# A change to a kernel

A Trainium2 kernel in raw Bass. Each change is traced through the code before it is run; then its result is given, and at the end why.

## The inputs

From the reference program:

~~~python
kernel_name = 'mk_gnn_preln_d4_gnn_r16_55f4eb'
~~~

The reference program's inputs, by name, type and shape:

~~~text
x: float32 [6250, 128]
src: int32 [200000]
dst: int32 [200000]
L0_gnn_W: float32 [128, 128]
L0_gnn_b: float32 [128]
L1_gnn_W: float32 [128, 128]
L1_gnn_b: float32 [128]
L2_gnn_W_in: float32 [128, 128]
L2_gnn_b_in: float32 [128]
L2_gnn_W_out: float32 [128, 128]
L2_gnn_b_out: float32 [128]
L2_gnn_w_ih: float32 [384, 256]
L2_gnn_w_hh: float32 [384, 128]
L2_gnn_b_ih: float32 [384]
L2_gnn_b_hh: float32 [384]
L3_gnn_W1: float32 [128, 128]
L3_gnn_a1_src: float32 [4, 32]
L3_gnn_a1_dst: float32 [4, 32]
L3_gnn_b1: float32 [128]
L3_gnn_g1: float32 [128]
L3_gnn_beta1: float32 [128]
L3_gnn_W2: float32 [128, 128]
L3_gnn_a2_src: float32 [4, 32]
L3_gnn_a2_dst: float32 [4, 32]
L3_gnn_b2: float32 [128]
L3_gnn_g2: float32 [128]
L3_gnn_beta2: float32 [128]
~~~

## The kernel

This version passes the check below. Parts that the changes do not touch are left out, as marked.

~~~python
import concourse.bass as bass
from concourse import mybir
from contextlib import ExitStack
def gnn_kernel(nc, a, out):
    f32, bf16, f32r = mybir.dt.float32, mybir.dt.bfloat16, mybir.dt.float32r
    i32, u32, i16, u16 = mybir.dt.int32, mybir.dt.uint32, mybir.dt.int16, mybir.dt.uint16
    ALU, ACT, AX = mybir.AluOpType, mybir.ActivationFunctionType, mybir.AxisListType
    ds = bass.ds
    P = 128
    N, D = a["x"].shape
    E = a["src"].shape[0]
    NB = -(-N // P)
    NP = NB * P
    TAIL = N - (NB - 1) * P
    H, FH = a["L3_gnn_a1_src"].shape
    EPS = 1e-5
    SLOPE = 0.2
    SPLIT = 3
    HALF = 2
    RW = D + 2 * H
    SW = D + H
# ... lines 22 to 26 left out
    PER_BANK = 3
# ... lines 28 to 30 left out
    assert RT % 2 == 0
    NCH = RT // 2
    CK = 2 * P
    MID = OT // 2
    STAIR = OT + 24
    GR = -(-NCH // 2)
    PB = 7
    NPB = NB // PB
    assert PB * NPB == NB
    SLOTS = GR * NPB
    SHARE = 10
    LW = 2 * P
    KEYS = OVR * P
    SORT = 1 << 18
    SC = SORT // P
    EP = 125
    EC = E // EP
    assert EP * EC == E
    BT = 32
    BATCHES = -(-E // (P * BT))
# ... lines 51 to 56 stand in the diff
    NCB = NB // CB
    NO_ROW = TILES * P
    def dram(name, shape, dt):
        return nc.dram_tensor(name, shape, dt, kind="Internal").ap()
    key_d = dram("keys", [KEYS], i32)
    src_d = dram("sources", [KEYS], i32)
    list_d = dram("edge_rows", [OVR + 1, LW], f32)
    count_d = dram("counts", [NCH, P, NB * CK], bf16)
    x2_d = dram("node_parts", [NP, HALF * D], f32)
    reset_d = dram("segment_resets", [OVR, P], f32)
    plane_d = dram("score_planes", [4 * OT, P, 2, P], f32)
    place_d = dram("segment_places", [P, OVR], bf16)
    other_d = dram("gather_rows", [P, TILES], u32)
    group_d = dram("group_resets", [H, OVR + 2], f32)
    xs_d = dram("x_spill", [P, NB * D], f32)
    scr_d = [dram(f"sort_scratch{t}", [SORT], f32) for t in range(2)]
    table_d = [dram(f"table{k}", [NP, RW], f32) for k in range(2)]
    bias_d = dram("segment_terms", [OVR * P + NP, H], f32)
    rows_d = dram("degree_rows", [2, 2, NP], f32)
    sums_d = dram("segment_sums", [TILES * P + 1, RW], f32)
    ctx = ExitStack()
    with ctx:
# ... lines 79 to 84 left out
        arena = sb("arena", [P, 40064], f32)
# ... lines 86 to 88 left out
        def AR(lo, n):
            return arena[:, lo:lo + n]
# ... lines 91 to 94 left out
        AT = AR(25088, 6400)
        O3 = AR(36864, OT * 192).bitcast(bf16).rearrange("p (q t f) -> p q t f", t=SPLIT, f=D)
# ... lines 97 to 136 left out
        source = list_rows[:, :, 0:P]
# ... lines 138 to 147 left out
        PARTS = ((0, 24), (24, NB))
        HALVED = (((0, 12), (12, 24)), ((24, 36), (36, NB)))
        CO = [c for c in range(NCH) if c > MID] + [c for c in range(MID + 1)]
        GW = 4
        GROUPS = -(-NB // GW)
        inv_wide = [AR(1024 * t, 1024).rearrange("p (k n) -> p k n", k=2) for t in range(2)]
        has_wide = rounded("has_wide", [P, 2, 512], 34688)
        degree_rows = AR(39360, 2 * P)[0:2 * NB]
        aT = [AR(2048 + 1024 * t, 1024).rearrange("p (k n) -> p k n", k=2) for t in range(2)]
        rz = [AR(4096 + 1024 * t, 1024).rearrange("p (k n) -> p k n", k=2) for t in range(2)]
        normed_rows = AT[:, 0:NP].rearrange("p (b f) -> p b f", f=D)
        norm_work = AR(35712, CB * D).rearrange("p (b f) -> p b f", f=D)
        hT0 = [AR(36608 + 384 * t, 384) for t in range(3)]
        hT, nn, gt, new = ([AR(6144 + 1024 * v + 512 * t, 512) for t in range(2)] for v in range(4))
        TAB = AR(13056, NB * RW).rearrange("p (b f) -> p b f", f=RW)
        ring = [AR(4352 * t, 4352).rearrange("p (g r) -> p g r", r=RW) for t in range(RING)]
        onehot = AR(19720, BT * P).rearrange("p (g d) -> p g d", d=P)
        out_rows = AR(23816, 4352).rearrange("p (g r) -> p g r", r=RW)
        PA = 31
# ... lines 167 to 172 stand in the diff
        PARTED = [slice(b, min(b + 7, hi)) for lo, hi in ((0, PA), (PA, NB)) for b in range(lo, hi, 7)]
        def parted(blk):
            home = blk.start >= PA
            return parts3[home][:, blk.start - PA * home:blk.stop - PA * home, :, :]
        raw, seg_max, weight = (AR(32520 + P * t, P) for t in range(3))
        lined = AR(32904, P)
        chunk_terms = AR(34320, H * P)
        chunk_resets = AR(34832, P)
        chunk_planes = AR(34960, H * P).rearrange("p (h e) -> p h e", h=H)
        plane_in = [AR(35848 + 260 * t, 260) for t in range(2)]
        first_al = AR(40000, OT * H).rearrange("p (q h) -> p q h", h=H)
        hT3 = [AR(6664 + 384 * t, 384) for t in range(3)]
        first_term = AR(19720, OT * RW).rearrange("p (q f) -> p q f", f=RW)
        own = AR(0, NB * RW).rearrange("p (b f) -> p b f", f=RW)
        far_part = AR(8432, OT * (RW + 1)).rearrange("p (q f) -> p q f", f=RW + 1)
        group_max = AR(28168, OVR)[0:H]
        ACC = AR(20216, NB * (RW + 1)).rearrange("p (b f) -> p b f", f=RW + 1)
        far_hot = AR(26932, LOW * P).rearrange("p (s n) -> p s n", n=P)
        UA = AR(26932, NP).rearrange("p (b f) -> p b f", f=D)
# ... lines 192 to 275 left out
        source_in = [vec[:, 2 * t:2 * t + 2, :].bitcast(bf16) for t in range(2)]
        block_at = shift[:, :].bitcast(bf16).rearrange("p (t e) -> p t e", t=2)
        third_source = hot_at
# ... lines 279 to 281 left out
        PS = ctx.enter_context(nc.psum_tensor("PS", [P, 8, 512], f32))
# ... lines 283 to 285 left out
        for name in ["edges_loaded", "vec_loaded", "x_loaded", "const_ready",
# ... lines 287 to 297 left out
                     "table_ready", "table_stored", "bias_set", "first_rows", "chunk_in", "chunk_done", "plane_stored", "scores_lined", "rows_in_0", "rows_in_1",
# ... lines 299 to 301 left out
                     "pick_hot", "pick_used", "rows_picked", "far_clear", "far_in0", "far_in1", "far_turned", "group_done", "far_back",
# ... lines 303 to 308 left out
        def need(eng, name, value):
            if not (isinstance(value, int) and value <= 0):
                eng.wait_ge(s[name], value)
# ... lines 312 to 354 left out
        GPB = -(-BT // PER_BANK)
# ... lines 356 to 358 left out
        PIECES = ((0, 12), (12, 24), (24, BT))
# ... lines 360 to 365 left out
        HALVES = (range(0, 4), range(4, NCB))
        def blocks_of(i):
            return slice(CB * HALVES[i][0], CB * HALVES[i][-1] + CB)
        def chunk_of(g):
            return min(PER_BANK * g + PER_BANK - 1, NB - 1) // CB
        def last_group(c):
            return (CB * c + CB - 1) // GW
        def projected(g):
            return [u for u in range(XG) if last_group(chunk_of(u)) + 3 == g]
        STORED = ((0, 8), (8, 11), (11, XG))
        PER_LAYER = 16 * len(STORED) + 16
        def stored(j):
            return PER_LAYER * j + 16 * len(STORED)
        def due(c, lag):
            def at(g):
                return min(chunk_of(min(g + (lag > 1), XG - 1)) + lag, NCB)
            return [g for g in range(XG) if at(g) == c]
        LOW_HOT = 12
        def low_sums(c):
# ... lines 385 to 401 stand in the diff
        @block.sync
        def _(sp):
            sp.dma_start(dst_i, a["dst"].rearrange("(p j) -> p j", p=EP)).then_inc(s["edges_loaded"], 16)
            sp.dma_start(next_key[0:EP - 1, :], a["dst"].rearrange("(p j) -> p j", p=EP)[1:EP, 0:2])\
              .then_inc(s["edges_loaded"], 16)
            sp.wait_ge(s["pad_ready"], 9)
            sp.dma_start(key_d[E:KEYS].rearrange("(p j) -> p j", p=112), pad_k).then_inc(s["pad_stored"], 16)
            sp.dma_start(src_d[E:KEYS].rearrange("(p j) -> p j", p=112), pad_s).then_inc(s["pad_stored"], 16)
            sp.dma_start(list_d[0:1, :], pad_row).then_inc(s["list_stored"], 16)
            sp.dma_start(X[:, 0:NB - 1, :], a["x"][0:(NB - 1) * P, :].rearrange("(b p) f -> p b f", p=P))\
              .then_inc(s["x_loaded"], 16)
            sp.dma_start(X[0:TAIL, NB - 1, :], a["x"][(NB - 1) * P:N, :]).then_inc(s["x_loaded"], 16)
            sp.wait_ge(s["listed"], 1)
            sp.wait_ge(s["pad_stored"], 32)
            sp.dma_start(kchunk, key_d.rearrange("(q p e) -> p q e", p=P, e=P)).then_inc(s["chunk_loaded"], 16)
            sp.dma_start(schunk, src_d.rearrange("(q p e) -> p q e", p=P, e=P)).then_inc(s["chunk_loaded"], 16)
            for n, name in enumerate(vec_names):
                sp.dma_start(vec[:, n, :], a[name].partition_broadcast(P)).then_inc(s["vec_loaded"], 16)
            for k, name in enumerate(col_names):
# ... lines 421 to 460 left out
            for k in range(3):
                for m in range(SLOTS):
# ... lines 463 to 469 left out
                    if k == 0 and 14 <= m < 14 + H:
                        for x in range(4):
                            sp.dma_start(plane_d.rearrange("(q x) (h t) c e -> x h t q c e", x=4, h=H)[x, m - 14, :, :, 0, :],
                                         same[BT * x:BT * x + BT, :, :]).then_inc(s["segs_stored"], 16)
# ... lines 474 to 512 left out
            def store_table(j, x):
                lo, hi = (min(PER_BANK * u, NB) for u in STORED[x])
                sp.wait_ge(s["table_ready"], XG * j + STORED[x][1])
                sp.dma_start(table_d[j][P * lo:P * hi, :].rearrange("(b p) f -> p b f", p=P), TAB[:, lo:hi, :])\
                  .then_inc(s["table_stored"], 16)
            for j in range(2):
# ... lines 519 to 522 left out
                    sp.dma_start(xs_d, X[:, :, :].rearrange("p b f -> p (b f)")).then_inc(s["x_moved"], 16)
                store_table(j, 2)
                if j == 0:
                    sp.wait_ge(s["segs_stored"], 16 * (4 + 4 * H))
                    sp.dma_start(places, place_d).then_inc(s["segs_loaded"], 16)
                    sp.dma_start(other, other_d).then_inc(s["segs_loaded"], 16)
                sp.wait_ge(s["bias_set"], 16 * NB * (j + 1))
                def load_chunk(q):
                    need(sp, "chunk_done", OT * j + q)
                    sp.dma_start(chunk_terms, bias_d[P * q * P:P * (q + 1) * P, :].rearrange("(t e) h -> t (e h)", e=P))\
                      .then_inc(s["chunk_in"], 16)
                    sp.dma_start(chunk_resets, reset_d[P * q:P * (q + 1), :]).then_inc(s["chunk_in"], 16)
                def store_chunk(q):
                    sp.wait_ge(s["chunk_done"], OT * j + q + 1)
                    for x in range(4):
                        sp.dma_start(plane_d[4 * q + x, :, 1, :].rearrange("(h t) e -> t h e", h=H),
                                     chunk_planes[BT * x:BT * x + BT, :, :]).then_inc(s["plane_stored"], 16)
                def terms(k):
                    n = BATCHES * j + k
                    need(sp, "logits", n - 1)
# ... lines 543 to 561 stand in the diff
                terms(0)
                terms(1)
                for k in range(BATCHES):
                    n = BATCHES * j + k
                    by_tile = sums_d[BT * k * P:BT * (k + 1) * P, :].rearrange("(t e) w -> e t w", e=P)
                    sp.wait_ge(s["tops_in"], n + 1)
                    if k == BATCHES - 1:
                        for lo, hi in PIECES[:-1]:
                            sp.wait_ge(s["sums_taken"], GPB * n + hi // PER_BANK)
                            sp.dma_start(by_tile[:, lo:hi, :], out_rows[:, lo:hi, :]).then_inc(s[f"sums_stored{n % 2}"], 16)
                    sp.wait_ge(s["sums_taken"], GPB * (n + 1))
                    sp.dma_start(far[BT * k % P:BT * k % P + BT, BT * k // P, :], out_rows[0:1, :, :])\
                      .then_inc(s[f"far_in{n % 2}"], 16)
                    lo = PIECES[-1][0] if k == BATCHES - 1 else 0
                    sp.dma_start(by_tile[:, lo:BT, :], out_rows[:, lo:BT, :]).then_inc(s[f"sums_stored{n % 2}"], 16)
                    if k % 4 == 0 and k // 4 + 1 < OT and k + 4 < BATCHES:
                        load_chunk(k // 4 + 1)
                    if k % 4 == 1 and k // 4 + 1 < OT and k + 3 < BATCHES:
                        store_chunk(k // 4 + 1)
                    if k + 2 < BATCHES:
                        terms(k + 2)
                    if k + 3 < BATCHES:
                        sources(k + 3)
                    if k == BATCHES - 2:
                        sp.dma_start(group_reset, group_d).then_inc(s["group_in"], 16)
                        sp.wait_ge(s["rows_picked"], picked_ahead(j, BATCHES))
                        sp.dma_start(TAB, table_d[j].rearrange("(b p) f -> p b f", p=P)).then_inc(s["table_stored"], 16)
            sp.wait_ge(s["rows_picked"], picked_ahead(1, BATCHES))
# ... lines 590 to 598 left out
        def _(pool):
# ... lines 600 to 605 left out
            g_.memset(pad_row[:, 0:P], float(NO_KEY)).then_inc(s["pad_ready"], 1)
            g_.memset(bias_fill, FAR).then_inc(s["pad_ready"], 1)
            g_.memset(no_sums[:, 0:SW], 0.0).then_inc(s["pad_ready"], 1)
            g_.memset(no_sums[:, SW:RW], FAR).then_inc(s["pad_ready"], 1)
# ... lines 610 to 756 left out
            for q in range(OT):
                g_.indirect_dma_start(out=O2[:, q, :, :].bitcast(f32).rearrange("p t f -> p (t f)"), out_offset=None, in_=x2_d[:, :],
                                      in_offset=bass.IndirectOffsetOnAxis(ap=first_idx[:, q:q + 1], axis=0))\
                  .then_inc(s["far_rows"], 16)
            pool.wait_ge(s["fills_stored"], 144)
            for j in range(2):
                for b in range(NB):
                    if b % PER_BANK == 0:
                        pool.wait_ge(s["table_ready"], XG * j + b // PER_BANK + 1)
                    g_.indirect_dma_start(out=bias_d[:, :],
                                          out_offset=bass.IndirectOffsetOnAxis(ap=bias_idx[:, b:b + 1], axis=0),
                                          in_=TAB[:, b, SW:RW], in_offset=None).then_inc(s["bias_set"], 16)
                pool.wait_ge(s["table_stored"], stored(j))
                for q in range(OT):
                    g_.indirect_dma_start(out=first_term[:, q, :], out_offset=None, in_=table_d[j][:, :],
                                          in_offset=bass.IndirectOffsetOnAxis(ap=first_idx[:, q:q + 1], axis=0))\
                      .then_inc(s["first_rows"], 16)
                if j == 0:
                    pool.wait_ge(s["segs_loaded"], 32)
                for k in range(BATCHES):
# ... lines 777 to 782 stand in the diff
                            pool.wait_ge(s["pick_used"], picked_ahead(j, k - 1) + PAUSES.index(i) + 1)
                        g_.indirect_dma_start(out=ring[n % RING][:, i, :], out_offset=None, in_=table_d[j][:, :],
                                              in_offset=bass.IndirectOffsetOnAxis(ap=other[:, t:t + 1], axis=0))\
                          .then_inc(s[f"rows_in_{n % RING}"], 16)
                for b in range(2):
                    pool.wait_ge(s[f"sums_stored{b}"], 16 * stores(j, b))
                    pool.wait_ge(s[f"far_in{b}"], 16 * done_batches(j, b))
                for b in range(NB):
                    g_.indirect_dma_start(out=own[:, b, :], out_offset=None, in_=sums_d[:, :],
                                          in_offset=bass.IndirectOffsetOnAxis(ap=sum_idx[:, OT + b:OT + b + 1], axis=0))\
                      .then_inc(s[f"own_in{int(b // CB in HALVES[1])}"], 16)
        @block.scalar
        def _(act):
            c_ = nc.scalar
            def turn_keys(j):
                act.wait_ge(s["tr_rows"], j + 1)
                if j >= 2:
                    act.wait_ge(s["cmp_ready"], 8 * (j - 1))
                c_.activation(keysT[j % 2].rearrange("p x r -> p (x r)"), PS[:, 6 + j % 2, 0:P].bitcast(bf16), ACT.Copy)\
                  .then_inc(s["keys_turned"], 1)
            turn_keys(0)
            for j in range(RT):
                for g in range(8):
# ... lines 806 to 809 left out
                    at = 16 * (m % 16)
                    c_.activation(AB[c % 2][:, :, at:at + 16].rearrange("p s (k r) -> p s k r", k=2),
# ... lines 812 to 967 left out
            for j in range(2):
                act.wait_ge(s["table_ready"], XG * (j + 1))
                act.wait_ge(s["x_moved"], 16)
                for blk in PARTED:
                    c_.activation(parted(blk)[:, :, 0, :], TAB[:, blk, 0:SW], ACT.Copy).then_inc(s["part_hi"], 1)
# ... lines 973 to 976 left out
                def take_sums(n):
# ... lines 978 to 980 left out
                    for g in range(0, BT, PER_BANK):
                        m = GPB * n + g // PER_BANK
                        width = min(PER_BANK, BT - g)
                        act.wait_ge(s["seg_sums"], m + 1)
                        c_.activation(out_rows[:, g:g + width, 0:SW],
                                      PS[:, 4 + m % 2, 0:width * SW].rearrange("p (t f) -> p t f", f=SW), ACT.Copy)\
                          .then_inc(s["sums_taken"], 1)
                for k in range(BATCHES):
# ... lines 989 to 991 left out
                    act.wait_ge(s[f"rows_in_{n % RING}"], 16 * rows_through(n))
                    need(act, "rows_picked", picked_ahead(j, k + 1))
                    need(act, "scores_turned", n)
                    c_.activation(lined.rearrange("p (h g) -> p g h", h=H), ring[n % RING][:, :, D:SW], ACT.Copy)\
# ... lines 996 to 1002 left out
                    c_.activation(ring[n % RING][:, :, D:SW], PS[:, 2, 0:H * BT].rearrange("p (h t) -> p t h", h=H), ACT.Copy)\
# ... lines 1004 to 1008 left out
                    c_.activation(out_rows[:, :, SW:RW], PS[:, 1, 0:H * BT].rearrange("p (h t) -> p t h", h=H), ACT.Copy)\
# ... lines 1010 to 1017 left out
                for i in range(2):
                    act.wait_ge(s["top_logit"], 2 * j + i + 1)
                    part = tops[:, :, blocks_of(i), :]
                    c_.activation(part, part, ACT.Exp).then_inc(s["top_weight"], 1)
# ... lines 1022 to 1038 left out
        def _(pe):
# ... lines 1040 to 1053 left out
            def turn(j, slot, ring):
                pe.wait_ge(s["picked"], j + 1)
                need(pe, "keys_turned", j - 1)
                at = PS[:, 6 + slot, 0:P].bitcast(bf16)
                t_.transpose(at[:, 0:P], kb[slot], ident16[:, :])
                t_.transpose(at[:, P:2 * P], grow[ring][:, P + 64:LW].bitcast(bf16), ident16[:, :]).then_inc(s["tr_rows"], 1)
# ... lines 1060 to 1094 left out
            def tables_behind(t):
# ... lines 1096 to 1100 left out
                if t == 3:
                    pe.wait_ge(s["turn_src"], 2)
                    pe.wait_ge(s["segs_ready"], 1)
                    for q in range(OT):
                        last = t_.transpose(PSf[:, 2048 + q * P:2048 + (q + 1) * P], source[:, q, :], ident[:, :])
# ... lines 1106 to 1147 left out
            def stair(k, t, tile):
                pe.wait_ge(s["stair_hot"], STAIR * k + t + 1)
                need(pe, "stair_added", STAIR * k + t - 3)
                for part in range(SPLIT):
                    last = t_.matmul(PS[:, 4 + t % 4, 0:CK], O3[:, ds(tile, 1), part, :].rearrange("p o f -> p (o f)"), hots[t % 4],
                                     start=(part == 0), stop=(part == SPLIT - 1))
# ... lines 1154 to 1162 left out
            def aggregate(k, own, weight=None):
                if k == 0:
                    pe.wait_ge(s["vec_loaded"], 16 * WEIGHTS)
                for m in range(SLOTS):
                    g, p = m // NPB, m % NPB
                    piece_rows(k, m, own)
                    if k == 0:
                        for t, at in ((2, 11), (3, 14), (4, 17), (5, 20)):
                            if m == at:
# ... lines 1172 to 1195 left out
            for m, (v, c, s_) in enumerate(LOADS):
# ... lines 1197 to 1205 left out
                for h in range(2):
# ... lines 1207 to 1210 left out
                    for b in range(lo, hi, 4):
# ... lines 1212 to 1215 left out
                        for t in range(HALF):
                            row = O2[:, j, t, :] if j < OT else X2[:, j - OT, t, :]
                            last = t_.matmul(PS[:, bank, 0:w * P].rearrange("p (s l) -> p s l", l=P), row,
# ... lines 1219 to 1229 left out
            def cell_gates(g):
# ... lines 1231 to 1235 left out
                for at, lo, alone in ((7, 2 * D, True), (4, 0, False), (5, D, False)):
                    t_.matmul(PS[:, at, 0:w], whh[:, lo:lo + D], h1, start=True, stop=alone)
                pe.wait_ge(s[f"cell_in{g % 2}"], 64 * (g // 2 + 1))
                for x, at in enumerate((4, 5, 6)):
                    t_.matmul(PS[:, at, 0:w], gate_bias[x], has_wide[:, g % 2, 0:w], start=(at == 6), stop=False)
                for k in range(2):
                    pe.wait_ge(s["gru_aT"], 2 * g + k + 1)
                    for at, lo in ((4, 0), (6, 2 * D), (5, D)):
                        last = t_.matmul(PS[:, at, 0:w], wih[:, k, lo:lo + D], aT[g % 2][:, k, 0:w], start=False,
# ... lines 1245 to 1311 left out
            def turn_scores(n):
                pe.wait_ge(s["scores_lined"], n + 1)
                need(pe, "scores_taken", n)
                t_.transpose(PS[:, 0, 0:P], lined, ident[:, :]).then_inc(s["scores_turned"], 1)
            def turn_weights(n):
                pe.wait_ge(s["weights"], n + 1)
                need(pe, "weighed", 4 * n)
                need(pe, "tops_in", n)
                t_.transpose(PS[:, 2, 0:P], weight, ident[:, :]).then_inc(s["weights_turned"], 1)
                t_.transpose(PS[:, 1, 0:P], seg_max, ident[:, :]).then_inc(s["tops_turned"], 1)
            def segment_sums(n):
                for g in range(BT):
                    m = GPB * n + g // PER_BANK
                    if g % PER_BANK == 0:
                        need(pe, "sums_taken", m - 1)
                    if g % 8 == 0:
                        pe.wait_ge(s["hot_ready"], 4 * n + g // 8 + 1)
                        pe.wait_ge(s["weighed"], 4 * n + g // 8 + 1)
                    last = t_.matmul(sums_bank(n, g), onehot[:, g, :], ring[n % RING][:, g, 0:SW], start=True, stop=True)
# ... lines 1331 to 1344 stand in the diff
                for b in range(2):
                    pe.wait_ge(s[f"far_in{b}"], 16 * done_batches(j, b))
                for q in range(OT):
                    last = t_.transpose(PSf[0:H, q * P:(q + 1) * P], far[:, q, SW:RW], ident[:, :])
                last.then_inc(s["far_turned"], 1)
                pe.wait_ge(s["group_done"], j + 1)
                for q in range(OT):
                    last = t_.transpose(PS[:, 4, q * H:(q + 1) * H], group_max[:, q * P:(q + 1) * P], ident[0:H, 0:H])
                last.then_inc(s["far_back"], 1)
                pe.wait_ge(s["far_ready"], j + 1)
                for t in range(LOW):
                    if t % 16 == 0:
                        pe.load(low_regs, low_qi[0:1, t:t + 16])
                        tiles = [pe.snap(r, min_val=0, max_val=OT - 1) for r in low_regs]
                    c = t // PER_BANK
                    if t % LOW_HOT == 0:
                        pe.wait_ge(s["low_hot"], -(-LOW // LOW_HOT) * j + t // LOW_HOT + 1)
                    if t < NB:
                        if t % PER_BANK == 0 and c >= 7:
                            pe.wait_ge(s[f"low_copied{(c - 7) % 2}"], low_copied(j, c - 7))
                        at = PS[:, c % 7, t % PER_BANK * (RW + 1):(t % PER_BANK + 1) * (RW + 1)]
                    else:
                        if t == NB:
                            for x in range(2):
                                pe.wait_ge(s[f"low_copied{x}"], low_copied(j, XG - 1 - (XG - 1 - x) % 2))
                        need(pe, "low_added", (OT - 1) * j + t - NB - 6 if t - NB >= 7 else (OT - 1) * j)
                        at = PS[:, (t - NB) % 7, 0:RW + 1]
                    last = t_.matmul(at, far_hot[:, t, :], far_part[:, ds(tiles[t % 16], 1), :].rearrange("p o f -> p (o f)"),
                                     start=True, stop=True)
                    if t >= NB - 1 or t % PER_BANK == PER_BANK - 1:
                        last.then_inc(s["low_sums"], 1)
            def column_sums(view, name, j):
                for c in range(NCB):
                    pe.wait_ge(s[name], NCB * j + c + 1)
                    lo, hi = CB * c, min(CB * c + CB, NB - 1)
                    for b in range(lo, hi, 4):
                        w = min(4, hi - b)
                        t_.matmul(PS[:, 7, 0:w * D], ones[:, :], view[:, b:b + w, :].rearrange("p b f -> p (b f)"),
                                  start=(b == 0), stop=False)
                t_.matmul(PS[:, 7, 0:D], ones[0:TAIL, :], view[0:TAIL, NB - 1, :], start=False, stop=True)\
                  .then_inc(s["bn_sum"], 1)
            pe.wait_ge(s["vec_loaded"], 16 * WEIGHTS)
# ... lines 1387 to 1392 stand in the diff
                        segment_sums(n - 1)
                    turn_scores(n)
                    if 0 < k < BATCHES - 1:
                        segment_sums(n - 1)
                    turn_weights(n)
                    if k + 1 < BATCHES:
                        pick_rows(j, k + 1)
                segment_sums(BATCHES * (j + 1) - 1)
                far_groups(j)
                column_sums(UA, "added", j)
                column_sums(UB, "bn_squared", j)
        @block.vector
        def _(dve):
            v_ = nc.vector
            chained = [0]
            def link(ins):
                chained[0] += 1
                ins.then_inc(s["dve_chain"], 1)
                dve.wait_ge(s["dve_chain"], chained[0])
# ... lines 1412 to 1451 left out
            link(v_.tensor_tensor(first_lo, iota_row[:, :].unsqueeze(1).broadcast_to([P, OT, P]),
                                  first_f[:, 1, :].unsqueeze(2).broadcast_to([P, OT, P]), ALU.is_equal))
            link(v_.tensor_tensor(first_blk, iota_row[:, 0:NB].unsqueeze(1).broadcast_to([P, OT, NB]),
                                  first_f[:, 0, :].unsqueeze(2).broadcast_to([P, OT, NB]), ALU.is_equal))
            dve.sem_inc(s["hist_src"])
            link(v_.tensor_copy(match[:, OT:RT], node_id[:, :]))
            link(v_.tensor_scalar(first_idx[:, :], first, float(NP - 1), None, ALU.min))
# ... lines 1459 to 1463 left out
            total, upto, before = (cnt[:, t, 0:NB] for t in (1, 2, 3))
            link(v_.tensor_copy(total, PS[:, 1, 0:NB]))
            link(v_.tensor_tensor_scan(upto, total, total, 0.0, ALU.add, ALU.max))
            link(v_.tensor_tensor(before, upto, total, ALU.subtract))
            link(v_.tensor_tensor(before, before, PS[:, 2, 0:NB], ALU.add))
            link(v_.tensor_copy(row_idx[:, OT:RT], before))
# ... lines 1470 to 1480 left out
            link(v_.tensor_scalar(stair_c[:, :], stair_c[:, :], float(CK), None, ALU.mult))
            link(v_.tensor_scalar(stair_q[:, :], stair_q[:, :], float(OT - 1), None, ALU.min))
            link(v_.tensor_tensor(pick, iota_row[:, 0:OT].unsqueeze(1).broadcast_to([P, 40, OT]),
                                  stair_q[:, :].unsqueeze(2).broadcast_to([P, 40, OT]), ALU.is_equal))
# ... lines 1485 to 1494 left out
            link(v_.tensor_scalar(last_f[:, :], last_f[:, :], float(NB - 1), None, ALU.min))
# ... lines 1496 to 1498 left out
            link(v_.tensor_scalar(low_q[:, :], low_q[:, :], float(OT - 1), None, ALU.min))
# ... lines 1500 to 1502 left out
            link(v_.tensor_tensor(pick_low, iota_row[:, 0:OT].unsqueeze(1).broadcast_to([P, 64, OT]),
                                  low_q[:, :].unsqueeze(2).broadcast_to([P, 64, OT]), ALU.is_equal))
            link(v_.tensor_tensor(pick_low, pick_low, first.unsqueeze(1).broadcast_to([P, 64, OT]), ALU.mult))
            link(v_.tensor_reduce(low_rel[:, :], pick_low, AX.X, ALU.add))
            link(v_.scalar_tensor_tensor(low_rel[:, :], low_b[:, :], -float(P), low_rel[:, :], ALU.mult, ALU.add))
# ... lines 1508 to 1510 left out
            def pick_row(j):
# ... lines 1512 to 1518 left out
                v_.scalar_tensor_tensor(kb[j % 2], keys, match[:, j:j + 1], grow[j % 4][:, P:P + 64].bitcast(bf16),
                                        ALU.is_equal, ALU.mult).then_inc(s["picked"], 1)
            pick_row(0)
            for j in range(RT):
# ... lines 1523 to 1525 left out
                for v in range(4):
                    need(dve, "row_sums", 2 * (4 * j + v - 1))
                    blk, lo = (keysT[j % 2][:, x, 32 * v:32 * v + 32].unsqueeze(1) for x in range(2))
                    v_.tensor_tensor(OHlo[v % 2], iotarep, lo.broadcast_to([P, P, 32]), ALU.is_equal)\
                      .then_inc(s["cmp_ready"], 1)
                    v_.tensor_tensor(OHsb[v % 2], iotarep[:, 1:NB + 1, :], blk.broadcast_to([P, NB, 32]), ALU.is_equal)\
                      .then_inc(s["cmp_ready"], 1)
            link(v_.tensor_scalar(lower[:, 0:NB], cnt[:, 3, 0:NB], float(P), -float(P), ALU.mult, ALU.add))
            link(v_.tensor_tensor(lower[:, 0:NB], lower[:, 0:NB], less[:, :], ALU.add))
            link(v_.tensor_scalar(lower[:, 0:NB], lower[:, 0:NB], 0.0, None, ALU.max))
            link(v_.memset(lower[:, NB:NB + 1], float(E)))
# ... lines 1537 to 1602 left out
            def tables_behind(t):
                if t == -2:
                    link(v_.tensor_scalar(valid[:, 0, :], deg[:, :], 1.0, None, ALU.min))
                    link(v_.tensor_scalar(valid[:, 1, :], less[:, :], float(P), None, ALU.is_lt))
# ... lines 1607 to 1610 left out
                    link(v_.tensor_scalar(stat[:, 2, :], lower[:, 0:NB], -float(OVR * P), None, ALU.add))
# ... lines 1612 to 1614 left out
                    link(v_.tensor_scalar(bias_idx[:, :], stat[:, 2, :], float(OVR * P), None, ALU.add))
                    link(v_.tensor_scalar(stat[:, 2, :], lower[:, 0:NB], -float(NO_ROW), None, ALU.add))
                    link(v_.tensor_tensor(stat[:, 2, :], stat[:, 2, :], valid[:, 1, :], ALU.mult))
                    link(v_.tensor_scalar(sum_idx[:, OT:RT], stat[:, 2, :], float(NO_ROW), None, ALU.add))
                    link(v_.tensor_scalar(sum_idx[:, 0:OT], tile_id[:, :], float(P), float(NO_ROW), ALU.mult, ALU.min))
                by_place = iota_row[:, :].unsqueeze(1).broadcast_to([P, OT, P])
                if t == -1:
# ... lines 1622 to 1624 left out
                    link(v_.tensor_tensor(same[:, :, 1:P], keys[:, :, 1:P], keys[:, :, 0:P - 1], ALU.is_equal))
# ... lines 1626 to 1631 left out
                if t == 1:
                    link(v_.scalar_tensor_tensor(source, list_rows[:, :, P:P + 64].bitcast(bf16), float(P),
                                                 list_rows[:, :, P + 64:LW].bitcast(bf16), ALU.mult, ALU.add))
                    link(v_.tensor_scalar(source, source, -float(P), 0.0, ALU.add, ALU.max))
# ... lines 1636 to 1646 left out
                if t == 4:
# ... lines 1648 to 1651 left out
                    link(v_.tensor_tensor(group_same[:, 1:OVR], group_first[:, 1:OVR], group_first[:, 0:OVR - 1], ALU.is_equal))
# ... lines 1653 to 1677 left out
            def take_group(k, g):
# ... lines 1679 to 1685 left out
                if lo < hi:
                    if lo == OT:
                        dve.wait_ge(s["sums_clear"], k + 1)
                    part = AT[:, (lo - OT) * P:(hi - OT) * P]
                    link(v_.tensor_tensor(part, part, bank[:, (lo - 4 * g) * P:(hi - 4 * g) * P], ALU.add))
# ... lines 1691 to 1696 left out
            def split_tiles(k, g):
                tiles = min(4, OT - 4 * g)
                src = PS[:, g % 2, 0:tiles * P].rearrange("p (q f) -> p q f", f=D)
                parts = [O3[:, 4 * g:4 * g + tiles, x, :] for x in range(SPLIT)]
# ... lines 1701 to 1705 left out
            def make_step(k, t):
                need(dve, "stair_sums", STAIR * k + t - 3 if t >= 4 else 0)
                v_.tensor_scalar(hots[t % 4], iota256[:, :], stair_rel[:, t:t + 1], None, ALU.is_equal).then_inc(s["stair_hot"], 1)
            def add_step(k, t, col):
                dve.wait_ge(s["stair_sums"], STAIR * k + t + 1)
                part = AT[:, ds(col, CK)]
                v_.tensor_tensor(part, part, PS[:, 4 + t % 4, 0:CK], ALU.add).then_inc(s["stair_added"], 1)
                dve.wait_ge(s["stair_added"], STAIR * k + t + 1)
            def sums_of(k, take=None):
                for m in range(SLOTS):
# ... lines 1716 to 1718 left out
                    if k == 0:
                        if 3 <= m < NMG - 1:
                            norm_parts(0, "low", m + 1)
                        for t, at in ((-2, 7), (-1, 9), (0, 10), (1, 11), (2, 14), (3, 17), (4, 20), (5, 23)):
                            if m == at:
# ... lines 1724 to 1908 left out
                need(dve, "plane_stored", 64 * (OT * j + q))
                link(v_.tensor_copy(chunk_terms[:, 0:H], first_al[:, q, :]))
                by_head = chunk_terms.rearrange("p (e h) -> p h e", h=H)
                for h in range(H):
                    last = v_.tensor_tensor_scan(chunk_planes[:, h, :], chunk_resets, by_head[:, h, :], FAR, ALU.add, ALU.max)
                last.then_inc(s["chunk_done"], 1)
            def make_hot(n, k):
                for x in range(4):
                    need(dve, "seg_sums", GPB * (n - 1) + (8 * x + 7) // PER_BANK + 1 if n else 0)
                    t = BT * k + 8 * x
                    v_.tensor_tensor(onehot[:, 8 * x:8 * x + 8, :], PS[:, 3, 0:P].unsqueeze(1).broadcast_to([P, 8, P]),
                                     places[:, t:t + 8].unsqueeze(2).broadcast_to([P, 8, P]), ALU.is_equal)\
                      .then_inc(s["hot_ready"], 1)
            def weigh(n):
                dve.wait_ge(s["weights_in"], n + 1)
                for x in range(4):
                    feats = ring[n % RING][:, 8 * x:8 * x + 8, 0:D].rearrange("p g (h f) -> p g h f", f=FH)
                    by_tile = PS[:, 2, 0:H * BT].rearrange("p (h t) -> p t h", h=H)[:, 8 * x:8 * x + 8, :]
                    v_.tensor_tensor(feats, feats, by_tile.unsqueeze(3).broadcast_to([P, 8, H, FH]), ALU.mult)\
# ... lines 1928 to 1947 stand in the diff
                n = BATCHES * j + k
                dve.wait_ge(s["pick_used"], p + 1)
                if k >= RING:
                    dve.wait_ge(s["seg_sums"], GPB * (n - RING + 1))
                v_.tensor_reduce(ring[n % RING][:, BT - picks(k) + t, 0:SW],
                                 PS[:, 6 + p % 2, 0:SPLIT * SW].rearrange("p (t f) -> p f t", f=SW), AX.X, ALU.add)\
                  .then_inc(s["rows_picked"], 1)
            pick_list = [(j, k, t) for j in range(2) for k in range(BATCHES) for t in range(picks(k))]
            col_low = [dve.alloc_register(f"dve_low{t}") for t in range(OT - 1)]
            def far_groups(j):
                dve.wait_ge(s["sums_taken"], GPB * BATCHES * (j + 1))
                dve.wait_ge(s["group_in"], 16 * (j + 1))
                dve.wait_ge(s["far_turned"], j + 1)
                link(v_.tensor_tensor_scan(group_max, group_reset[:, 0:OVR], PSf[0:H, 0:OVR], FAR, ALU.add, ALU.max))
                link(v_.tensor_tensor_scan(group_max[:, ::-1], group_reset[:, 1:OVR + 1][:, ::-1], group_max[:, ::-1], FAR,
                                           ALU.add, ALU.max))
                dve.sem_inc(s["group_done"])
                dve.wait_ge(s["tops_in"], BATCHES * (j + 1))
                for b in range(2):
# ... lines 1967 to 1970 left out
                link(v_.tensor_tensor(far_w[:, :, :], far[:, :, SW:RW], most, ALU.subtract))
                dve.sem_inc(s["far_logit"])
                link(v_.tensor_tensor(far_part[:, :, SW:RW], most, is_first[:, :].unsqueeze(2).broadcast_to([P, OT, H]), ALU.mult))
# ... lines 1974 to 1978 left out
                link(v_.tensor_tensor(far_part[:, :, D:SW], far[:, :, D:SW], far_w[:, :, :], ALU.mult))
# ... lines 1980 to 1982 left out
                def steps_hot(lo):
                    hi = min(lo + LOW_HOT, LOW)
                    v_.tensor_tensor(far_hot[:, lo:hi, :], PS[:, 7, 0:P].unsqueeze(1).broadcast_to([P, hi - lo, P]),
                                     low_rel[:, lo:hi].unsqueeze(2).broadcast_to([P, hi - lo, P]), ALU.is_equal)\
# ... lines 1987 to 1998 left out
                for t in range(OT - 1):
                    dve.wait_ge(s["low_sums"], (XG + OT - 1) * j + XG + t + 1)
                    part = ACC[:, ds(blocks[t], 1), :]
                    v_.tensor_tensor(part, part, PS[:, t % 7, 0:RW + 1].unsqueeze(1), ALU.add).then_inc(s["low_added"], 1)
                    dve.wait_ge(s["low_added"], (OT - 1) * j + t + 1)
            def combine(j):
                def logits_of(i):
# ... lines 2006 to 2009 left out
                    link(v_.tensor_tensor(t[:, 1], ACC[:, blk, SW:RW], found.unsqueeze(2).broadcast_to([P, width, H]), ALU.add))
                    link(v_.tensor_tensor(t[:, 0], TAB[:, blk, D:SW], TAB[:, blk, SW:RW], ALU.add))
# ... lines 2012 to 2014 left out
                    link(v_.tensor_tensor(high, high, own[:, blk, SW:RW], ALU.max))
                    link(v_.tensor_tensor(t[:, 0], own[:, blk, SW:RW], high, ALU.subtract))
                    link(v_.tensor_tensor(t[:, 1:3], t[:, 1:3], high.unsqueeze(1).broadcast_to([P, 2, width, H]), ALU.subtract))
                    dve.sem_inc(s["top_logit"])
                def weights_of(i):
# ... lines 2020 to 2022 left out
                    link(v_.tensor_tensor(high, own[:, blk, D:SW], t[:, 0], ALU.mult))
                    link(v_.tensor_tensor(high, high, t[:, 2], ALU.add))
                    link(v_.tensor_tensor(ACC[:, blk, D:SW], ACC[:, blk, D:SW], t[:, 1], ALU.mult))
                    link(v_.tensor_tensor(high, high, ACC[:, blk, D:SW], ALU.add))
# ... lines 2027 to 2041 left out
                dve.wait_ge(s["table_stored"], PER_LAYER * (j + 1))
# ... lines 2043 to 2049 left out
                        weights_of(1)
            v_.memset(far[:, OT - 1, 0:SW], 0.0).then_inc(s["far_clear"], 1)
            v_.memset(far[:, OT - 1, SW:RW], FAR).then_inc(s["far_clear"], 1)
            dve.wait_ge(s["segs_loaded"], 32)
            for t in range(2):
                link(v_.memset(plane_in[t][:, P:P + 2], FAR))
            for j in range(2):
                dve.wait_ge(s["table_ready"], XG * (j + 1))
                link(v_.tensor_copy(PS[:, 3, 0:P], iota_row[:, :]))
                def low(c):
                    blk = PARTED[c]
                    dve.wait_ge(s["part_mid"], part_count(j, c + 1))
                    v_.tensor_tensor(parted(blk)[:, :, 2, :], work3[c % 2][:, 0:blk.stop - blk.start, :], parted(blk)[:, :, 1, :],
                                     ALU.subtract).then_inc(s["parts_ready"], 1)
                for c, blk in enumerate(PARTED):
                    dve.wait_ge(s["part_hi"], 3 * NMG + part_count(j, c + 1))
                    need(dve, "parts_ready", 3 * NMG + part_count(j, c - 1) if c >= 2 else 0)
                    v_.tensor_tensor(work3[c % 2][:, 0:blk.stop - blk.start, :], TAB[:, blk, 0:SW], parted(blk)[:, :, 0, :], ALU.subtract)\
                      .then_inc(s["rest"], 1)
                    if c >= 1:
# ... lines 2070 to 2079 stand in the diff
                for k in range(BATCHES):
                    n = BATCHES * j + k
                    if k == BATCHES - 1:
                        make_hot(n, k)
                    score(n)
                    if k < BATCHES - 1:
                        make_hot(n, k)
                    weigh(n)
                    if k + 1 < BATCHES:
                        for t in range(picks(k + 1)):
                            place_rows(j, k + 1, t)
                            ahead = picked_ahead(j, k + 1) + t + 2
                            if ahead < picked_ahead(j, BATCHES):
                                spot(ahead)
                            if t == 0 and k % 4 == 1 and k + 3 < BATCHES:
                                chunk(j, k // 4 + 1)
                far_groups(j)
                combine(j)
                sums = PS[:, 7, :].rearrange("p (k f) -> p f k", f=D)
# ... lines 2099 to 2158 left out
~~~

## The check

Each version is built for the chip and then run in the instruction-level simulator with its race detector on. The run must end, and the outputs must be finite and agree with the reference within bounds. A version can fail by a data race, a semaphore race, a deadlock, NaN or inf, wrong values, a read of memory that it has not written, or a refusal by the build. The simulator fills memory that was never written with NaN and refuses most reads of bytes that still belong to an earlier tile. The race detector takes semaphore waits and drains, with what follows from them, as order. Queue order serves between TensorE's matmuls and transposes, except in the row-tile case below; on another engine it does not order a compute instruction's write after an earlier compute instruction's read, whatever the distance. It also counts as data races, when nothing orders them, two engines on one PSUM bank and 32-partition quadrant, reads included; two matmuls from different row tiles of one tiling mode into one bank and quadrant; and two Pool instructions in which different Q7 cores both read or both write the same 16 partitions, the cores being counted from each operand's start partition. A wait on an engine's compute instruction covers its earlier compute instructions. Most reads of SBUF or PSUM bytes last written under another tensor's name are refused, padding included.

## Change 1, to the kernel above

~~~diff
--- before.py
+++ after.py
@@ -51,6 +51,7 @@
     TILES = BATCHES * BT
     RING = 3
     SLOTS_OF_PICKS = 2
+    EARLY_PICKS = 6
     PAUSES = (10, 20)
     LOW = OT + NB - 1
     CB = 7
@@ -167,6 +168,7 @@
         parts3 = (X[:, :, :].rearrange("p b f -> p (b f)")[:, 0:PA * 198].bitcast(bf16).rearrange("p (b t f) -> p b t f", t=SPLIT, f=SW),
                   AR(28168, (NB - PA) * 198).bitcast(bf16).rearrange("p (b t f) -> p b t f", t=SPLIT, f=SW))
         spots = [AR(13056 + 3136 * t, 3136).bitcast(bf16).rearrange("p (b e) -> p b e", e=P) for t in range(SLOTS_OF_PICKS)]
+        early_spots = [AR(lo, 3136).bitcast(bf16).rearrange("p (b e) -> p b e", e=P) for lo in (8704, 23816)]
         work3 = [AR(21488 + 924 * t, 924).rearrange("p (b f) -> p b f", f=SW) for t in range(2)]
         def parts_of(b):
             return parts3[b >= PA][:, b - PA * (b >= PA), :, :]
@@ -385,17 +387,21 @@
             width = min(PER_BANK, NB - PER_BANK * c)
             return PS[:, c % 7, 0:width * (RW + 1)].rearrange("p (b f) -> p b f", f=RW + 1)
         def picks(k):
-            return 3 if k >= 1 else 0
+            return 3 if k >= 1 else EARLY_PICKS
         def picked_ahead(j, k):
             return sum(picks(x) for x in range(BATCHES)) * j + sum(picks(x) for x in range(k))
         def gathered(k):
             return BT - picks(k)
         def rows_through(n):
             return sum(gathered(x % BATCHES) for x in range(n % RING, n + 1, RING))
-        def picked_to(j, k):
-            return (BATCHES - 1) * j + k
+        UNITS = BATCHES + 1
+        def unit_of(j, k, t):
+            return UNITS * j + (t // 3 if k == 0 else k + 1)
         def part_count(j, c):
             return len(PARTED) * j + c
+        def spot_home(p):
+            homes = early_spots if p % picked_ahead(1, 0) < EARLY_PICKS else spots
+            return homes[p % 2]
         def sums_bank(k, g):
             m = GPB * k + g // PER_BANK
             return PS[:, 4 + m % 2, (g % PER_BANK) * SW:(g % PER_BANK + 1) * SW]
@@ -543,19 +549,18 @@
                     sp.wait_ge(s["plane_stored"], 64 * (OT * j + k // 4 + 1))
                     sp.dma_start(plane_in[n % 2].rearrange("p (c e) -> p c e", c=2)[:, :, 0:P], plane_d[k])\
                       .then_inc(s[f"terms_in{n % 2}"], 16)
-                def sources(k):
-                    i = picked_to(j, k)
-                    before = (j, k - 2) if k > 2 else (j - 1, BATCHES - 3 + k)
-                    need(sp, "pick_hot", picked_ahead(*before) + 1 if i >= 3 else 0)
-                    if picks(k) == 3 and i >= 3:
-                        sp.wait_ge(s["pick_hot"], picked_ahead(*before) + 3)
-                    for t in range(picks(k)):
-                        row = 1 + BT * k + BT - picks(k) + t
-                        home = source_in[i % 2][:, t, :] if t < 2 else third_source[:, i % 2, :]
+                def sources(k, part=0):
+                    u = unit_of(j, k, 3 * part)
+                    need(sp, "pick_hot", 3 * (u - 1))
+                    for t in range(3):
+                        row = 1 + BT * k + BT - picks(k) + 3 * part + t
+                        home = source_in[u % 2][:, t, :] if t < 2 else third_source[:, u % 2, :]
                         sp.dma_start(home, list_d[row, P:LW].bitcast(bf16).partition_broadcast(P))\
-                          .then_inc(s[f"source_in{i % 2}"], 16)
+                          .then_inc(s[f"source_in{u % 2}"], 16)
                 load_chunk(0)
                 sp.wait_ge(s["far_clear"], 2)
+                sources(0)
+                sources(0, 1)
                 sources(1)
                 sources(2)
                 store_chunk(0)
@@ -777,6 +782,8 @@
                     n = BATCHES * j + k
                     if k >= RING:
                         pool.wait_ge(s["seg_sums"], GPB * (n - RING + 1))
+                    if k == 2:
+                        pool.wait_ge(s["pick_used"], picked_ahead(j, 1))
                     for i in range(gathered(k)):
                         t = BT * k + i
                         if k >= RING and i in PAUSES:
@@ -1331,14 +1338,14 @@
                     if g % PER_BANK == PER_BANK - 1 or g == BT - 1:
                         last.then_inc(s["seg_sums"], 1)
             def pick_rows(j, k):
-                if k == 1:
+                if k == 0:
                     pe.wait_ge(s["parts_ready"], 3 * NMG + part_count(j, len(PARTED)))
                 for t in range(picks(k)):
                     p = picked_ahead(j, k) + t
                     need(pe, "rows_picked", p - 1)
                     pe.wait_ge(s["pick_hot"], p + 1)
                     for b in range(NB):
-                        last = t_.matmul(PS[:, 6 + p % 2, 0:SPLIT * SW], spots[p % 2][:, b, :], parts_of(b).rearrange("p t f -> p (t f)"),
+                        last = t_.matmul(PS[:, 6 + p % 2, 0:SPLIT * SW], spot_home(p)[:, b, :], parts_of(b).rearrange("p t f -> p (t f)"),
                                          start=(b == 0), stop=(b == NB - 1))
                     last.then_inc(s["pick_used"], 1)
             def far_groups(j):
@@ -1387,6 +1394,7 @@
             for j in range(2):
                 if j == 1:
                     project(j)
+                pick_rows(j, 0)
                 for k in range(BATCHES):
                     n = BATCHES * j + k
                     if k == BATCHES - 1:
@@ -1928,20 +1936,21 @@
                       .then_inc(s["weighed"], 1)
             def spot(p):
                 j, k, t = pick_list[p]
-                i = picked_to(j, k) - 1
-                source = source_in[(i + 1) % 2]
+                u = unit_of(j, k, t)
+                t = t % 3
+                source = source_in[u % 2]
                 if t == 0:
-                    dve.wait_ge(s[f"source_in{(i + 1) % 2}"], 16 * picks(k) * (i // 2 + 1))
+                    dve.wait_ge(s[f"source_in{u % 2}"], 48 * (u // 2 + 1))
                     link(v_.scalar_tensor_tensor(block_at, source[:, :, P:2 * P], node_id[:, 0:1], source[:, :, 0:P],
                                                  ALU.is_equal, ALU.mult))
                 if t == 2:
-                    third = third_source[:, (i + 1) % 2, :]
+                    third = third_source[:, u % 2, :]
                     link(v_.scalar_tensor_tensor(third_at, third[:, P:2 * P], node_id[:, 0:1], third[:, 0:P],
                                                  ALU.is_equal, ALU.mult))
                 at = block_at[:, t, :] if t < 2 else third_at
                 need(dve, "pick_used", p - 1)
                 for b in range(NB):
-                    last = v_.tensor_scalar(spots[p % 2][:, b, :], at, float(b + 1), None, ALU.is_equal)
+                    last = v_.tensor_scalar(spot_home(p)[:, b, :], at, float(b + 1), None, ALU.is_equal)
                 last.then_inc(s["pick_hot"], 1)
             def place_rows(j, k, t):
                 p = picked_ahead(j, k) + t
@@ -2070,10 +2079,14 @@
                         low(c - 1)
                 low(len(PARTED) - 1)
                 dve.wait_ge(s["parts_ready"], 3 * NMG + part_count(j, len(PARTED)))
-                dve.wait_ge(s["bias_set"], 16 * NB * (j + 1))
-                dve.wait_ge(s["table_stored"], stored(j))
                 for x in range(2):
-                    spot(picked_ahead(j, 1) + x)
+                    spot(picked_ahead(j, 0) + x)
+                for t in range(EARLY_PICKS):
+                    place_rows(j, 0, t)
+                    if t == EARLY_PICKS - 2:
+                        dve.wait_ge(s["bias_set"], 16 * NB * (j + 1))
+                        dve.wait_ge(s["table_stored"], stored(j))
+                    spot(picked_ahead(j, 0) + t + 2)
                 dve.wait_ge(s["first_rows"], 16 * OT * (j + 1))
                 link(v_.tensor_copy(first_al, first_term[:, :, SW:RW]))
                 chunk(j, 0)
~~~

### Trace

**Step 1. The hunks.**
- a: `EARLY_PICKS = 6`.
- b: `early_spots`, two arena views of 3136 words at 8704 and 23816.
- c: `picks(0)` goes 0 to 6; `UNITS`, `unit_of` replace `picked_to`; `spot_home(p)` chooses a view.
- d: SP `sources(k, part)`, semaphores `source_in0/1`, waits on `pick_hot`, and two extra calls.
- e: Pool waits on `pick_used` at `k == 2`.
- f: PE `pick_rows` waits on `parts_ready` at `k == 0` and uses `spot_home`, banks 6 and 7.
- g: PE calls `pick_rows(j, 0)` before the batch loop.
- h: DVE `spot` indexes by unit.
- i: DVE runs early spots and placements before and across its `bias_set`/`table_stored` waits.

**Step 2. Sizes.** A row of `parts3` holds 198 words, so 396 bf16 = `SPLIT * SW` and SW = 132. A ring of 4352 words is BT = 32 rows of RW = 136, hence D = 128, H = 4. `spots` of 3136 words is 6272 bf16 = 49 * 128, so NB = 49. RT even makes OT odd. `first_term` from 19720 must stay clear of `work3` at 21488, and 13 * 136 = 1768 fits exactly. With OT = 13, KEYS = 212992. `pad_k` needs (KEYS - E) divisible by 112, and E must be divisible by 125: E = 200000 gives 12992 = 112 * 116. The neighbouring solutions are 14000 away: 186000 needs only 12 chunks, and 214000 exceeds KEYS. So BATCHES = ceil(200000 / 4096) = 49 and TILES = 1568.

**Step 3. Counts after hunk c.** Picks per layer: 6 + 48 * 3 = 150. UNITS = 50. Layer 0, k = 0: units 0 and 1; k = 1: unit 2; k = 48: unit 49. Layer 1 begins at unit 50. `picked_ahead(1, 0)` = 150, and 150 % 2 = 0, so slot parity carries over. `spot_home(0..5)` and `spot_home(150..155)` are the early views, the rest the old ones.

**Step 4. Can the source buffers be overwritten early, or can their semaphores mix?** Unit u needs `pick_hot` >= 3(u - 1), meaning units 0 to u - 2 are fully spotted, and u - 2 is the previous user of buffer u % 2. Unit 50 needs 147, which is units 0 to 48. The spot wait for unit 50 is 48 * 26; even units 0 to 48 give 25 and unit 50 makes 26. Each unit issues exactly three DMAs of 16. Increments for u follow the consumption of u - 2, so no wait can be met by a later unit. This holds.

**Step 5. Does a cycle arise between SP and DVE?** SP issues `sources(0)`, `sources(0, 1)`, `sources(1)` (needs 3), then `sources(2)` (needs 6). DVE spots 0 and 1, then place 0, spot 2, place 1, spot 3, place 2, spot 4, place 3, spot 5: `pick_hot` reaches 6 using units 0 and 1 only. Spot 6, at t = 4, needs unit 2, whose wait of 3 is long met. SP's earlier `bias_set` wait depends on Pool, which needs `table_ready` and not the picks. The later `place_rows(j, 1, 0)` spots 6 + 0 + 2 = 8, the next after 7. PE runs p = 0 with `need(rows_picked, p - 1)` and `pick_hot` p + 1, matching that order. No deadlock here.

**Step 6. Do the old `spots` still start late enough?** They lie at 13056 to 19328, inside TAB. The first such write is spot(6), at t = 4, after `bias_set` and `table_stored`. ACT's TAB reads precede the `parts_ready` total. That move is guarded.

**Step 7. Early view 1, words 23816 to 26952.** It lies in `out_rows`. ACT's first `out_rows` writes of a layer come after score and transposes of batch 0, behind `need(act, "rows_picked", picked_ahead(j, k + 1))`, at j = 0 the value 6. `rows_picked` 6 follows DVE's wait on `pick_used` 6, so PE has read the view. `work3` ends at 23336 and `parts3` starts at 28168. For j = 1 the `out_rows` DMAs of layer 0 were awaited by Pool through `sums_stored` and `far_in` before `own`, and the new table depends on that. Closed.

**Step 8. Bank 6 and 7 for `pick_rows(j, 0)`.** PE waits for all `parts_ready` of the layer. DVE's read of `sums` in bank 7 precedes its own `parts_ready` increments. Closed on the printed lines.

**Step 9. Early view 0, words 8704 to 11840.** Ring t starts at 4352 * t, so this is the head of `ring[2]`. Pool gathers into `ring[n % RING]` with `n = BATCHES * j + k`. For j = 0, n = k, and ring[2] is first hit at k = 2. There the new line `if k == 2: pool.wait_ge(s["pick_used"], picked_ahead(j, 1))` waits for 6, after which PE has finished the early views. Layer 0 is ordered.

**Step 10. The same for j = 1.** Now n = 49 + k. k = 0 gives 49 % 3 = 1, ring[1]. k = 1 gives 50 % 3 = 2, ring[2]. k = 2 gives 51 % 3 = 0, ring[0]. The wait therefore stands one batch too late. Is there another wait before k = 1's gathers? `if k >= RING` excludes it. Before the loop Pool waits for `table_ready` and `table_stored` = stored(1), and `segs_loaded` only at j = 0. PAUSES apply only when k >= RING. So after 26 gathers for k = 0, Pool issues 29 gathers for k = 1 into ring[2], words 8704 to 12648, which cover the whole view.

**Step 11. Does DVE or PE wait on those gathers instead?** DVE writes `spot_home(150)` = early view 0 after `parts_ready`, and later p = 152 and 154. PE reads them in `pick_rows(1, 0)`. Neither waits on `rows_in_2`, and the DVE waits on `bias_set` and `table_stored` come only at t = 4. `bias_set` is signalled by DMAs before the gathers and gives no order against them. ACT consumes ring[2] later, which orders nothing backwards. The DMA writes and the DVE writes and PE reads of the same SBUF bytes are unordered. On timing, wrong one-hots or destroyed gathered rows could also follow.

**Step 12. Destination of early rows.** `place_rows(1, 0, t)` writes ring[1] rows 26 to 31, words 7888 to 8704; gathers for k = 0 stop at row 25. No overlap with `hT3`, which ends at 7816.

**Step 13. Weighing.** The source units, the counts, view 1 and the PSUM banks hold. The Pool guard is keyed to k while the ring is keyed to n, and 49 is not a multiple of 3, so layer 1's batch 1 gathers into the early spot buffer with no order. The missing order is there on every schedule; altered values would need unlucky timing and would be met later. The forecast is a data race in SBUF between Pool's indirect DMA and DVE or PE in the second layer.

Verdict before the run: it fails with a data race (chance of passing: 4 in 100).

### Result

The version failed with a data race.

~~~text
RaceCondition: Single-core race (core 0)
WRITE(arena) without proper synchronization with prior op WRITE(arena) which is DVE instruction #11652, but this WRITE is only synchronized with DVE instructions through #11533. The current op is SDMA packets on SWDGE queue 0 (qPoolDynamic) engines 0,1,2,3,4,5,6,7,8,9,10,11,12,13,14,15 (#1694 on engine 0).
Prior Instruction I-78013 : DVE TensorScalarPtr wait:S[pick_used]>=151 out=[dt.bfloat16@arena_set+17408:[[80128, 128], [1, 128]]] in=[dt.bfloat16@corner_set:[[256, 128], [1, 128]], 1] op0=AluOpType.is_equal reverse0=False op1=AluOpType.bypass reverse1=False apply_transpose=False is_tensor_scalar_addr=False is_scalar_tensor_tensor=False is_tensor_tensor_scan=False negate_second_output=False 
Current Instruction I-13309 :  PL DMACopy out=[dt.float32@arena_set+8704:[[40064, 128], [1, 136]]] in=[dt.float32@table1_set:[[136, 6272], [1, 136]], dt.uint32@arena_set+37744:[[40064, 128], [1, 1]], R[Pool_last_index_13307]] queue=qPoolDynamic mode=Copy oob_is_err=True cce_op=AluOpType.bypass single_packet=False ant_dge_precooked=False  update:S[rows_in_2]+=16
~~~

## Trying a fix

Steps 10 and 11 found this. DVE I-78013, waiting for `pick_used` 151, is `spot(152)` at bf16 offset 17408, word 8704; Pool's I-13309 gathers `table1` there under `rows_in_2`. The guard must follow `n`, covering batch 1 of layer 1 and batch 2 of layer 0.

~~~diff
--- before.py
+++ after.py
@@ -783,5 +783,5 @@
                     if k >= RING:
                         pool.wait_ge(s["seg_sums"], GPB * (n - RING + 1))
-                    if k == 2:
+                    if k < RING and n % RING == 2:
                         pool.wait_ge(s["pick_used"], picked_ahead(j, 1))
                     for i in range(gathered(k)):
~~~

The wait stands at n = 2 for count 6 and at n = 50 for count 156, before the first gather of each layer into `ring[2]`. Count 156 says PE has read all early one-hots, whose DVE writes PE awaited. Those picks need the sources, `bias_set` and `table_stored`, none of which needs batch 1's gathers, so no cycle arises. The remaining risk is a second-layer fault in left-out lines that this race hid. Chance of passing: 88 in 100.

The patched version passed the check.

The pass confirms that the wait keyed to `n` closes the race in layer 1 and that the added wait brings no deadlock; the patched version was not run on a chip. It cures the fault and keeps every early pick. It gives up the overlap of layer 1's batch 1 gathers with those picks. A count of 155 would cover the last even pick, 154; waiting for 156 takes in one pick of the other view too. The argument before the run listed too much: on the printed lines the six early picks need `bias_set` only through SP's wait ahead of `sources`, and they do not need `table_stored` of their own layer, because DVE makes the sixth one-hot at `t == 3`, before its own waits for both. That no cycle arises is unaffected.

## Why change 1 failed

The rule is the check's: a DMA write over bytes that an engine has written or read must be ordered after those accesses by semaphore waits or drains, or by what follows from them. Before the change the one-hots lay only in `spots`, from word 13056, where the three ring slots end, so no gather could meet them. A chip would be exposed too: by the Trainium skill's architecture page, engines order only through semaphores, and unsynchronised access is a real hazard. One-hots or gathered rows could be overwritten.

The trace in hindsight. The forecast was right. Step 10 decided it by running n = 49, 50, 51 against a guard keyed to k, and step 11 showed that DVE has no wait against `rows_in_2`. The result also bears out 150 picks per layer from step 3. Step 2 reached OT = 13 by assuming that `first_term` must end at `work3`, and E by fitting divisors. The message confirms 6272 table rows, so NB = 49, and the 150 picks give BATCHES = 49; it does not show OT. Step 7 leaned on left-out ACT lines for the first `out_rows` write, and did not test view 1 against layer 0's `ACC`, `far_hot` or `UA`. Step 9 likewise tested view 0 only against the ring, and not against `gt`, `new` or layer 0's `far_part`, which share words with it. The patched version keeps both views where they were and passed.

To carry over. When a new buffer borrows a ring slot and its guard is keyed to the per-layer index, compute the slot from the running index in every layer, especially where the batch count is not a multiple of the ring length.
